# A change to a kernel

A Trainium2 kernel in raw Bass. Each change is traced through the code before it is run; then its result is given, and at the end why.

## The inputs

From the reference program:

~~~python
kernel_name = 'mk_cond_seq_d4_seqx_r4_a5e1bf'
~~~

The reference program's inputs, by name, type and shape:

~~~text
x: float32 [8, 512, 256]
cond_256: float32 [8, 64]
L0_cond_norm_w: float32 [256, 64]
L0_cond_up_w: float32 [2048, 256]
L0_cond_down_w: float32 [256, 1024]
L1_cond_Wd: float32 [128, 256]
L1_cond_bd: float32 [128]
L1_cond_Wu: float32 [256, 128]
L1_cond_bu: float32 [256]
L1_cond_Wdd: float32 [32768, 64]
L1_cond_bdd: float32 [32768]
L1_cond_Wdu: float32 [32768, 64]
L1_cond_bdu: float32 [32768]
L2_cond_attn_gamma_w: float32 [256, 64]
L2_cond_attn_beta_w: float32 [256, 64]
L2_cond_W_q: float32 [256, 256]
L2_cond_W_k: float32 [256, 256]
L2_cond_W_v: float32 [256, 256]
L2_cond_W_o: float32 [256, 256]
L2_cond_attn_alpha_w: float32 [256, 64]
L2_cond_ffn_gamma_w: float32 [256, 64]
L2_cond_ffn_beta_w: float32 [256, 64]
L2_cond_gate_w: float32 [1024, 256]
L2_cond_hidden_w: float32 [1024, 256]
L2_cond_out_w: float32 [256, 1024]
L2_cond_out_b: float32 [256]
L2_cond_ffn_alpha_w: float32 [256, 64]
L3_cond_weight: float32 [256]
L3_cond_bias: float32 [256]
L3_cond_lin_w: float32 [256, 64]
L3_cond_lin_b: float32 [256]
~~~

## The kernel

This version passes the check below. Parts that the changes do not touch are left out, as marked.

~~~python
from contextlib import ExitStack
import concourse.bass as bass
from concourse import mybir
F32 = mybir.dt.float32
F32R = mybir.dt.float32r
BF16 = mybir.dt.bfloat16
ACT = mybir.ActivationFunctionType
ALU = mybir.AluOpType
AX = mybir.AxisListType.X
P = 128
NB, L, D = 8, 512, 256
KD = D // P
C = 64
FF = 1024
KF = FF // P
BN = 128
NH, DH = 16, 16
GH = 4
NG = NH // GH
KT = L // P
# ... lines 21 to 38 left out
ACT_LAST = {(0, 0): 3, (0, 3): 5, (0, 6): 10, (1, 3): 13, (1, 5): 15}
# ... lines 40 to 45 left out
def build(nc, x, xT, condT, cond_w, vec, up_wT, down_wT, gen_w, gen_base, gen_bias,
          wqT, wkT, wvT, woT, gate_wT, hid_wT, out_wT, outT):
    ctx = ExitStack()
    with ctx:
        names = [0]
        def sb(c, name, shape, dt=F32):
            names[0] += 1
            return c.enter_context(nc.sbuf_tensor(f"{name}_{names[0]}", shape, dt))
# ... lines 54 to 59 left out
        gen = sb(ctx, "gen", [P, NB, 512])
# ... lines 61 to 65 left out
        mean_w = sb(ctx, "mean_w", [P, P])
        eps6 = sb(ctx, "eps6", [P, 1])
        eps5 = sb(ctx, "eps5", [P, 1])
        shared = sb(ctx, "shared", [P, NB * KT * D])
# ... lines 70 to 80 left out
        max_dram = nc.dram_tensor("maxima", [NB, NG, MPARTS, BLK, P // BLK, BLK], F32, kind="Internal").ap()
        all_stages(nc, ExitStack(), sb, pb, sem, x, xT, condT, cond_w, vec, up_wT, down_wT,
                   gen_w, gen_base, gen_bias, xres, gen, cv, vecs, c3, w2, afob, mean_w, eps6, eps5,
                   shared, load_attention_weights, gen_dram,
                   qo_dram, ko_dram, den_dram, rec_dram, max_dram, b_wload, (gate_wT, hid_wT, out_wT), c_wload, outT)
def all_stages(nc, ctx, sb, pb, sem, x, xT, condT, cond_w, vec, up_wT, down_wT,
               gen_w, gen_base, gen_bias, xres, gen, cv, vecs, c3, w2, afob, mean_w, eps6, eps5,
               shared, load_attention_weights, gen_dram,
# ... lines 89 to 94 stand in the diff
        ssq = sb(ctx, "ssq", [P, NT])
        rms = sb(ctx, "rms", [P, NT])
        r0 = sb(ctx, "r0", [P, NT])
        amax = sb(ctx, "amax", [P, 1])
        asc = sb(ctx, "asc", [P, 1])
        arc = sb(ctx, "arc", [P, 1])
        deq = sb(ctx, "deq", [P, 4])
        wabs = sb(ctx, "wabs", [P, 1])
        wmean = sb(ctx, "wmean", [P, 1])
        wrec = sb(ctx, "wrec", [P, 1])
        wdq = sb(ctx, "wdq", [P, 1])
        tb = sb(ctx, "tb", [P, KD, NB])
        mx = [sb(ctx, f"mx{i}", [P, BLK]) for i in range(2)]
# ... lines 108 to 114 left out
        def at(name, shape, dtype=F32):
            size = 2 if dtype == BF16 else 4
            for n in shape[1:]:
                size *= n
            t = nc.alloc_sbuf_tensor_at(name, shape, dtype, offset=place[0])
            place[0] += size
            assert size % 32 == 0 and place[0] <= place[1]
            return t
# ... lines 123 to 146 left out
        tmp = at("tmp", [P, L])
# ... lines 148 to 156 left out
        up_hi = at("up_hi", [P, KD, 2 * FF], F32R)
        up_lo = at("up_lo", [P, KD, 2 * FF], F32R)
# ... lines 159 to 168 left out
        sq = at("sq", [P, D])
# ... lines 170 to 189 left out
        region(EARLY + 2 * RING, GH * KT * L * 4)
        ffn_hi[1] = at("ffn_hi1", [P, KD, L], F32R)
# ... lines 192 to 203 stand in the diff
        opk = at("opk", [P, KD, L])
        with ExitStack() as banks:
# ... lines 206 to 213 left out
        av_ps = pb(ctx, "av_ps", [P, L])
        misc = pb(ctx, "misc_ps", [P, L])
        fgate_ps = [mx_ps[n][:] for n in range(2)]
        fhid_ps = [st_ps[n][:, 0] for n in range(2)]
# ... lines 218 to 224 stand in the diff
            "wv av_zeroed minus vaug_ones raw_hi raw_lo setup "
            "x1_hi x1_lo g_hi g_lo l1d_ps dn_f dn_hi dn_lo l1u_ps x2 sqa addA suma_ps lna rn "
            "t h h_hi h_lo qk_ps qk_hi qk_lo qk0_out qk1_out v_ps vtmp vaug "
            "mx_zeroed mx_ready mx_free mT m_hi m_lo max_out "
            "st_ready exp av_step oaug oden0_out oden1_out opk0_in opk1_in dens_in lnd rcp rec_out den_in on on_hi on_lo op_ps x3 "
            "sqf addF sumf_ps lnf rf").split()}
        ring = [sem(ctx, f"b_ring{g}_loaded") for g in range(NG)]
# ... lines 232 to 238 stand in the diff
            return slice(c, c + 512)
# ... lines 240 to 243 left out
        def opening(step):
            order = [(j, i) for j in (-1, 0) for i in range(NH)]
            taken = [0]
            def upto(j, i):
                while taken[0] < len(order) and order[taken[0]] <= (j, i):
# ... lines 249 to 254 stand in the diff
            with eng.Fori(3, NB - 1) as j:
# ... lines 256 to 258 left out
        def wait(eng, name, count):
            if not (isinstance(count, int) and count <= 0):
                eng.wait_ge(S[name], count)
        def wait_apart(eng, name, count, held):
            if isinstance(count, int):
# ... lines 264 to 267 left out
        def one(ap, i):
            return ap[:, bass.ds(i, 1)]
        def x_of(b, k):
            return one(xres, b)[:, :, k].rearrange("p a t -> p (a t)")
        def x_all(b):
            return one(xres, b).rearrange("p a k t -> p (a k) t")
# ... lines 274 to 280 left out
        def normalise_heads(engine, eng, f):
# ... lines 282 to 284 left out
            engine.tensor_tensor(opk[:], opk[:], hf[:], ALU.mult).then_inc(S["on"], 1)
        def low_heads(engine, eng, f):
            wait(eng, "on_hi", f + 1)
            engine.tensor_tensor(m_lo[:], opk[:], m_hi[:].bitcast(F32), ALU.subtract).then_inc(S["on_lo"], 1)
# ... lines 289 to 298 left out
        stat = (av_ps, misc)
        halves = [(hh, slice(hh * L // 2, (hh + 1) * L // 2)) for hh in range(2)]
        def both(ap):
            return ap.unsqueeze(1).broadcast_to([P, KD, ap.shape[1]])
        def wait_ffn(eng, name, count):
            if not (isinstance(count, int) and count <= 0):
                eng.wait_ge(F[name], count)
# ... lines 306 to 316 left out
        def _(sp):
# ... lines 318 to 467 left out
            for b, par, makes, ends in batches(sp):
                if ends:
                    sp.wait_ge(F["fin"], KD * b)
                    sp.dma_start(outT[bass.ds(b - 1, 1)].rearrange("a (k p) t -> p (a k) t", p=P), x_all(b - 1)) \
                        .then_inc(F["stored"], 16)
            for hh, cs in halves:
                sp.wait_ge(F["fin"], KD * (NB + hh))
                sp.dma_start(outT[NB - 1].rearrange("(k p) t -> p k t", p=P)[:, :, cs], xres[:, NB - 1, :, cs]) \
                    .then_inc(F["stored"], 16)
            sp.wait_ge(F["stored"], 16 * (NB + 1))
        @block.gpsimd
        def _(pool):
            nc.gpsimd.memset(cond_diag[:], 0.0).then_inc(A["cond_zeroed"], 1)
            nc.gpsimd.memset(ones[:], 1.0).then_inc(A["consts"], 1)
# ... lines 482 to 493 stand in the diff
            def sub(out, a, b):
                return nc.gpsimd.tensor_tensor(out, a, b, ALU.subtract)
# ... lines 496 to 501 left out
            def step(j, has_a, has_p, has_b, has_f, i):
# ... lines 503 to 509 left out
                if i < KT and has_b:
                    wait(pool, "vtmp", 2 * b + i // 2 + 1)
                    wait_apart(pool, "av_step", 4 * (NG * b - 1) + i + 1, (S["mx_zeroed"], 2))
# ... lines 513 to 518 left out
                if i == 5 and has_a:
                    wait(pool, "x1_hi", a + 1)
                    sub(m_lo[:], x_all(a), m_hi[:].bitcast(F32)).then_inc(S["x1_lo"], 1)
                if i == 8 and has_a:
                    wait(pool, "dn_hi", a + 1)
                    sub(dn_lo, tmp[:], dn_hi.bitcast(F32)).then_inc(S["dn_lo"], 1)
# ... lines 525 to 528 left out
                if i == 12 and has_a:
                    wait(pool, "sqa", a + 1)
                    nc.gpsimd.tensor_tensor(tmp[:], hf[:, 0], hf[:, 1], ALU.add).then_inc(S["addA"], 1)
# ... lines 532 to 535 left out
                    nc.gpsimd.tensor_tensor(tmp[:], hf[:, 0], hf[:, 1], ALU.add).then_inc(S["addF"], 1)
# ... lines 537 to 539 left out
                if i == NH - 1 and has_a:
                    wait_apart(pool, "rn", a + 1, (S["mx_zeroed"], 2))
                    if has_f:
                        wait_apart(pool, "addF", f + 1, (S["mx_zeroed"], 2))
                    for k in range(KD):
                        nc.gpsimd.tensor_tensor(hf[:, k], x_of(a, k), rn[:], ALU.mult).then_inc(S["t"], 1)
# ... lines 546 to 558 left out
        def _(act):
# ... lines 560 to 565 left out
            def copy_cond(m0, m1):
                nc.scalar.activation(cv[:, m0:m1].rearrange("p m k b -> p (m k b)"),
                                     gen_ps[:, m0 * KD * NB:m1 * KD * NB], ACT.Copy).then_inc(A["cv"], 1)
            def up_high(n):
                act.wait_ge(A[f"up{n}_loaded"], 16)
                nc.scalar.activation(up_hi[:, :, up_cols(n)], up_raw[:, :, up_cols(n)], ACT.Copy) \
                    .then_inc(A["up_hi"], 1)
            def squares(n0, n1):
                for n in range(n0, n1):
                    if n:
                        act.wait_ge(A["sq_chain"], n)
                    nc.scalar.activation(sq[:], xtok[:, n // KT, n % KT], ACT.Square,
                                         accum_out=ssq[:, n:n + 1]).then_inc(A["sq_chain"], 1)
            def roots(n0, n1):
                act.wait_ge(A["sq_chain"], n1)
# ... lines 581 to 586 stand in the diff
            act.wait_ge(A["xs_f"], 1)
            nc.scalar.activation(xs_hi[0][:], xs_f[:], ACT.Copy).then_inc(A["xs_hi"], 1)
# ... lines 589 to 601 left out
            def evac_qT(n):
# ... lines 603 to 605 left out
                nc.scalar.activation(qT[:], qT_ps[:], ACT.Copy).then_inc(A["qT"], 1)
            def evac_x1T(n, b, t):
                act.wait_ge(A["x1T_ps"], n + 1)
                nc.scalar.activation(xres[:, bass.ds(b, 1), :, t * P:(t + 1) * P]
                                     .rearrange("p a k t -> p (a k) t"),
                                     x1T_ps[:, :, 0:P], ACT.Copy).then_inc(A["x1T"], 1)
            def store_round(cc, r):
                act.wait_ge(A["gen_ps"], ROUNDS * cc + r + 1)
                if not (isinstance(cc, int) and cc == 0):
                    act.wait_ge(A[f"gen{r}_stored"], 64 * cc)
                nc.scalar.activation(gen_out[r][:], gen_ps[:], ACT.Copy).then_inc(A["gen"], 1)
                act.wait_ge(A["gen"], ROUNDS * cc + r + 1)
                for ct in range(4):
                    row = CROWS * cc + 2 * (4 * r + ct)
                    act.dma_start(gen_dram[:, :, bass.ds(row, 2), :].rearrange("h b p n -> (h b) (p n)"),
                                  gen_out[r][32 * ct:32 * ct + 2 * NB, :]).then_inc(A[f"gen{r}_stored"], 16)
            raw = shared
            def high_weights(names):
                act.wait_ge(wload, 64)
                for w in names:
                    n = "qko".index(w)
                    nc.scalar.activation(w_hi[w][:].rearrange("p k n -> p (k n)"), raw[:, n * 512:(n + 1) * 512],
                                         ACT.Copy).then_inc(S["raw_hi"], 1)
            def copy(out, in_):
                return nc.scalar.activation(out, in_, ACT.Copy)
            def evac_heads(b, g):
                wait(act, "av_step", 4 * (NG * b + g + 1))
                wait(act, f"opk{g % 2}_in", 64 * (2 * b + g // 2))
                wait(act, f"oden{g % 2}_out", 16 * (2 * b + g // 2))
                copy(oaug[g % 2][:], av_ps[:]).then_inc(S["oaug"], 1)
            def log_mean(out, ps, ready, count, name):
                wait(act, ready, count)
                nc.scalar.activation(out, ps, ACT.Ln, bias=eps6[:]).then_inc(S[name], 1)
# ... lines 639 to 644 stand in the diff
                    for k in range(KD):
                        wait(act, "t", KD * p + k + 1)
# ... lines 647 to 649 left out
                if 2 <= i < 6 and has_p:
# ... lines 651 to 655 left out
                    copy(stage[m % 2][:, 0], misc[:]).then_inc(S["qk_hi"], 1)
                if i == 5 and has_a:
                    wait(act, "qk_ps", 4 * a)
                    copy(m_hi[:], x_all(a)).then_inc(S["x1_hi"], 1)
                if i in (6, 7) and has_p:
# ... lines 661 to 663 left out
                    copy(vtmp[:, 2 * u:2 * u + 2].rearrange("p t n -> p (t n)"), misc[:]).then_inc(S["vtmp"], 1)
                if i == 8 and has_a:
                    wait(act, "l1d_ps", a + 1)
                    nc.scalar.activation(tmp[:], misc[:], ACT.Relu, bias=vecs[:, V_BD, 0:1]) \
                        .then_inc(S["dn_f"], 1)
                    wait(act, "dn_f", a + 1)
# ... lines 670 to 685 stand in the diff
                    if i % GH == 0:
                        wait(act, "av_step", 4 * (NG * b + g - 1))
                    if isinstance(b, int) and b == 0 and i == 0:
# ... lines 689 to 693 left out
                if i == 5 and has_f:
# ... lines 695 to 702 left out
                if i == 1 and has_a:
                    act.wait_ge(A["gend"], a + 1 if isinstance(a, int) else NB)
                    wait(act, "l1u_ps", 2 * a)
                    copy(g_hi[:], one(gen, a).rearrange("p a n -> p (a n)")).then_inc(S["g_hi"], 1)
                if i == 14 and has_a:
                    root(rn[:], a + 1, "lna", "rn")
                if i == 11 and has_a:
                    if has_f:
# ... lines 711 to 717 stand in the diff
                    nc.scalar.activation(hf[:], x_all(f), ACT.Square).then_inc(S["sqf"], 1)
                if i == 3 and has_f:
# ... lines 720 to 723 left out
            for i in range(NB // 2):
                first, last = i == 0, i == NB // 2 - 1
                for c in range(2):
                    for t in range(KT):
# ... lines 728 to 743 left out
                        if t == 1 and not (last and c):
                            act.wait_ge(A["xs_f"], 2 * i + c + 2)
                            nc.scalar.activation(xs_hi[1 - c][:], xs_f[:], ACT.Copy).then_inc(A["xs_hi"], 1)
# ... lines 747 to 756 left out
                        if n == 19:
                            high_weights("o")
                            nc.scalar.activation(wv[:].rearrange("p k n -> p (k n)"), raw[:, 3 * KD * D:4 * KD * D],
                                                 ACT.Copy).then_inc(S["wv"], 1)
# ... lines 761 to 773 left out
            for b, par, makes, ends in batches(act):
                for f in range(KF):
                    n = KF * b + f
                    if makes:
                        wait_ffn(act, "gate_done", n + 1)
                        wait_ffn(act, "pf", n - 1)
                        nc.scalar.activation(silu[f % 2], fgate_ps[f % 2], ACT.Silu).then_inc(F["silu"], 1)
# ... lines 781 to 790 stand in the diff
                        nc.scalar.activation(p_hi[f % 4][:], p_f, ACT.Copy).then_inc(F["p_hi"], 1)
                    if f == 2 and makes:
                        for k in range(KD):
                            wait_ffn(act, "t", KD * b + k + 1)
                            nc.scalar.activation(x_of(b, k), x_of(b, k), ACT.Identity,
                                                 bias=afob[:, k, bass.ds(b, 1)]).then_inc(F["xb"], 1)
# ... lines 797 to 803 stand in the diff
                    if f == 7 and ends:
                        wait_ffn(act, "e", b)
                        for k in range(KD):
                            nc.scalar.activation(x_of(b - 1, k), d[:, k], ACT.Identity, scale=w2[:, k:k + 1],
                                                 bias=c3[:, k, bass.ds(b - 1, 1)]).then_inc(F["fin"], 1)
            for hh, cs in halves:
                wait_ffn(act, "d", NB + hh)
# ... lines 811 to 817 stand in the diff
            for hh, cs in halves:
                wait_ffn(act, "e", NB + hh)
                for k in range(KD):
                    nc.scalar.activation(xres[:, NB - 1, k, cs], d[:, k, cs], ACT.Identity, scale=w2[:, k:k + 1],
                                         bias=c3[:, k, NB - 1:NB]).then_inc(F["fin"], 1)
        @block.vector
        def _(dve):
            def scaled_x(b):
                if isinstance(b, int):
# ... lines 827 to 838 left out
            def low_x(b, par):
# ... lines 840 to 842 left out
                nc.vector.tensor_tensor(xs_lo[par][:], xs_f[:], xs_hi[par][:].bitcast(F32),
                                        ALU.subtract).then_inc(A["xs"], 1)
            nc.vector.memset(gen_ps[:], 0.0).then_inc(A["gen_zeroed"], 1)
            dve.wait_ge(A["cv"], 1)
            nc.vector.tensor_scalar(cv[:, C_NORM], cv[:, C_NORM], 1.0, None, ALU.add).then_inc(A["c3"], 1)
            dve.wait_ge(A["c3"], 1)
            scaled_x(0)
            for n in range(4):
                dve.wait_ge(A["up_hi"], n + 1)
                nc.vector.tensor_tensor(up_lo[:, :, up_cols(n)], up_raw[:, :, up_cols(n)],
                                        up_hi[:, :, up_cols(n)].bitcast(F32), ALU.subtract).then_inc(A["up_lo"], 1)
# ... lines 854 to 866 left out
            nc.vector.tensor_scalar(wdq[:], wmean[:], 1.0 / 127.0, None, ALU.mult).then_inc(A["wq_chain"], 1)
# ... lines 868 to 891 left out
            def residual(n, b, t):
# ... lines 893 to 895 left out
                nc.vector.scalar_tensor_tensor(
                    out=x1[:], in0=y_ps[:, 0:D], scalar=deq[:, t:t + 1],
                    in1=xtok[:, bass.ds(b, 1), t].rearrange("p a d -> p (a d)"),
                    op0=ALU.mult, op1=ALU.add).then_inc(A["x1"], 1)
            def generated(b):
                if b == 0:
                    dve.wait_ge(A["gen_loaded"], 32)
                nc.vector.scalar_tensor_tensor(out=gen[:, b], in0=gen[:, b], scalar=0.1, in1=base[:],
                                               op0=ALU.mult, op1=ALU.add).then_inc(A["gend"], 1)
# ... lines 905 to 909 left out
            def step(j, has_a, has_p, has_b, has_f, i):
# ... lines 911 to 921 left out
                if 2 <= i < 6 and has_p:
                    m = i - 2
                    wait(dve, "qk_hi", 4 * p + m + 1)
                    nc.vector.tensor_tensor(stage[m % 2][:, 1], misc[:], stage[m % 2][:, 0].bitcast(F32),
                                            ALU.subtract).then_inc(S["qk_lo"], 1)
                if i in (10, 11) and has_a:
                    k = i - 10
                    wait(dve, "l1u_ps", KD * a + k + 1)
# ... lines 930 to 937 stand in the diff
                                                   op0=ALU.mult, op1=ALU.add).then_inc(S["x3"], 1)
                take_maxima(range(early, KT))
                if has_max(i, has_p, has_b) and split_group(i) is not None:
                    mb, h = head_of(j, i)
                    turn_max(NG * mb + split_group(i), split_group(i))
            upto = opening(step)
            dve.wait_ge(S["mx_zeroed"], 2)
            for i in range(NB // 2):
                first, last = i == 0, i == NB // 2 - 1
                for c in range(2):
                    for t in range(KT):
# ... lines 949 to 970 left out
                        nc.vector.tensor_scalar(asc[:], arc[:], 127.0, None, ALU.mult).then_inc(A["qchain"], 1)
# ... lines 972 to 997 left out
            nc.vector.memset(av_ps[:], 0.0).then_inc(S["av_zeroed"], 1)
            def normalise(b, par, stage):
                if stage == 0:
                    wait(dve, "rf", b + 1)
                    for k in range(KD):
                        nc.vector.scalar_tensor_tensor(out=tn[:, k], in0=x_of(b, k),
                                                       scalar=cv[:, C_GF, k, bass.ds(b, 1)],
                                                       in1=gen[:, bass.ds(b, 1)].rearrange("p a n -> p (a n)"),
                                                       op0=ALU.mult, op1=ALU.mult).then_inc(F["t"], 1)
                if stage == 1:
                    for k in range(KD):
                        wait_ffn(dve, "t", KD * b + k + 1)
                        nc.vector.tensor_scalar(ffn_hi[par][:, k], tn[:, k], cv[:, C_BF, k, bass.ds(b, 1)], None,
                                                ALU.add).then_inc(F["h"], 1)
                if stage == 2:
                    for k in range(KD):
                        wait_ffn(dve, "h", 2 * KD * b + k + 1)
                        nc.vector.scalar_tensor_tensor(out=ffn_lo[par][:, k], in0=tn[:, k],
                                                       scalar=cv[:, C_BF, k, bass.ds(b, 1)],
                                                       in1=ffn_hi[par][:, k].bitcast(F32),
                                                       op0=ALU.add, op1=ALU.subtract).then_inc(F["h"], 1)
            def split_weights(n):
                src, hi, lo = piece(*PIECES[n])
                if n < 4:
                    wait(dve, "st_ready", 2 * (NH * (NB - 1) + GH * 2))
                else:
                    wait(dve, "st_ready", 2 * NH * NB)
                dve.wait_ge(ffn_loaded[PIECES[n][0]], 16)
                nc.vector.tensor_copy(hi, src).then_inc(F["w_hi"], 1)
                wait_ffn(dve, "w_hi", n + 1)
                nc.vector.tensor_tensor(lo, src, hi.bitcast(F32), ALU.subtract).then_inc(F["w_lo"], 1)
            for turn in iterations(dve):
# ... lines 1030 to 1038 stand in the diff
                            normalise(0, 0, 1)
                            normalise(0, 0, 2)
            for n in (4, 5):
                split_weights(n)
            for b, par, makes, ends in batches(dve):
                for f in range(KF):
                    n = KF * b + f
                    if isinstance(b, int) and (b, f) in DVE_LAST:
                        step(*ending, DVE_LAST[b, f])
                    if makes:
                        wait_ffn(dve, "hid_done", n + 1)
                        wait_ffn(dve, "silu", n + 1)
# ... lines 1051 to 1056 stand in the diff
                            .then_inc(F["p_lo"], 1)
                    if f == 1 and ends:
                        wait_ffn(dve, "out_step", KF * b)
                        for k in range(KD):
                            wait_ffn(dve, "xb", KD * (b - 1) + k + 1)
                            nc.vector.scalar_tensor_tensor(out=x_of(b - 1, k), in0=fout_ps[k],
# ... lines 1063 to 1081 stand in the diff
                wait_ffn(dve, "out_step", KF * NB)
                for k in range(KD):
                    wait_ffn(dve, "xb", KD * (NB - 1) + k + 1)
                    nc.vector.scalar_tensor_tensor(out=xres[:, NB - 1, k, cs], in0=fout_ps[k][:, cs],
                                                   scalar=cv[:, C_AF, k, NB - 1:NB],
                                                   in1=xres[:, NB - 1, k, cs], op0=ALU.mult, op1=ALU.add) \
# ... lines 1088 to 1102 stand in the diff
        @block.tensor
        def _(pe):
# ... lines 1105 to 1115 left out
            def setup_products():
# ... lines 1117 to 1120 left out
                pe.wait_ge(A["down_abs"], 1)
                pe.wait_ge(A["consts"], 4)
                nc.tensor.matmul(gen_ps[:, 256:257], ones[:], wabs[:], start=True, stop=True) \
                    .then_inc(A["wsum"], 1)
            def up(ps, col, par, t, split=None):
                for half in range(2):
                    if split is not None:
                        pe.wait_ge(A["up_lo"], split + half)
# ... lines 1129 to 1157 left out
            def generate(cc, r, c):
                if r == 0:
                    pe.wait_ge(A[f"chunk{c}_loaded"], 16 * (cc // 2 + 1))
                if isinstance(cc, int) and cc == 0 and r == 0:
                    pe.wait_ge(A["wq_chain"], 1)
                else:
                    pe.wait_ge(A["gen"], ROUNDS * cc + r)
# ... lines 1165 to 1170 left out
            def take_misc(name_after, count_after):
                for use in free:
                    wait(pe, *use)
                free[:] = [(name_after, count_after)]
            def product(out, stat, mov, ks):
                steps = [(k, s, m) for k in ks for s, m in hi_lo_passes(stat, mov)]
                for n, (k, s, m) in enumerate(steps):
                    ins = nc.tensor.matmul(out, s(k), m(k), start=n == 0, stop=n == len(steps) - 1)
                return ins
# ... lines 1180 to 1185 stand in the diff
                r = h % 2 * HALF
# ... lines 1187 to 1189 left out
            def step(j, has_a, has_p, has_b, has_f, i):
                a, p, b, f = j + 1, j, j - 1, j - 2
                if i == 0 and not isinstance(j, int):
                    free[:] = [("lnf", j - 2)]
                elif i == 0 and j == NB - 1:
                    free[:] = [("lnf", j - 2)]
                if isinstance(j, int) and (j, i) == (-1, 7):
                    pe.wait_ge(A["gen"], ROUNDS * NCHUNK)
# ... lines 1198 to 1216 left out
                def weigh_values():
# ... lines 1218 to 1220 left out
                    if kt == 0:
                        wait(pe, "exp", 2 * GH * (G + 1))
                        wait(pe, "oaug", G)
# ... lines 1224 to 1267 left out
                if i == 7 and has_a:
                    take_misc("dn_f", a + 1)
                    wait(pe, "x1_lo", a + 1)
                    wait(pe, "g_lo", a + 1)
                    product(misc[:], (lambda k: g_hi[:, k * P:(k + 1) * P], lambda k: g_lo[:, k * P:(k + 1) * P]),
                            moving, range(KD)).then_inc(S["l1d_ps"], 1)
                if i in (9, 10) and has_a:
                    k0 = i - 9
                    take_misc("x2", KD * a + k0 + 1)
                    wait(pe, "dn_lo", a + 1)
# ... lines 1278 to 1285 stand in the diff
                        .then_inc(S["op_ps"], 1)
                if i == 13 and has_a:
# ... lines 1288 to 1297 stand in the diff
                first = i == 0
                for c in range(2):
                    for t in range(KT):
# ... lines 1301 to 1304 left out
                        if not first or u:
# ... lines 1306 to 1312 stand in the diff
                            down(n - 2)
# ... lines 1314 to 1362 left out
            for b, par, makes, ends in batches(pe):
                rows = (lambda k: ffn_hi[par][:, k], lambda k: ffn_lo[par][:, k])
                for f in range(KF):
# ... lines 1366 to 1371 stand in the diff
                    if makes:
                        wait_ffn(pe, "pf", n - 1)
# ... lines 1374 to 1387 stand in the diff
                        if isinstance(b, int) and b == 0 and g in (0, KF // 2):
                            wait_ffn(pe, "w_lo", 5 if g == 0 else 6)
                        if f == 2:
                            wait_ffn(pe, "x4", KD * b)
                        for k in range(KD):
                            ins = ffn_product(fout_ps[k], (lambda _: out_hi[2 * g // KF][:, g % (KF // 2), k * P:(k + 1) * P],
                                                         lambda _: out_lo[:, g, k * P:(k + 1) * P]),
# ... lines 1395 to 1400 stand in the diff
                    ins = ffn_product(fout_ps[k], (lambda _: out_hi[1][:, g - KF // 2, k * P:(k + 1) * P],
                                                   lambda _: out_lo[:, g, k * P:(k + 1) * P]),
                                      (lambda _: p_hi[g % 4][:], lambda _: p_lo[g % 4][:]), range(1),
# ... lines 1404 to 1414 stand in the diff
    from concourse.bass_utils import run_bass_kernel_spmd
# ... lines 1416 to 1428 left out
    def both(wd, wu):
        return np.concatenate([wd.reshape(BN, KD, P).transpose(2, 1, 0).reshape(P, KD * BN),
                               wu.reshape(D, BN).T], axis=1)
# ... lines 1432 to 1448 left out
~~~

## The check

Each version is built for the chip and then run in the instruction-level simulator with its race detector on. The run must end, and the outputs must be finite and agree with the reference within bounds. A version can fail by a data race, a semaphore race, a deadlock, NaN or inf, wrong values, a read of memory that it has not written, or a refusal by the build. The simulator fills memory that was never written with NaN and refuses most reads of bytes that still belong to an earlier tile.

## Change 1, to the kernel above

~~~diff
--- before.py
+++ after.py
@@ -89,6 +89,7 @@
                qo_dram, ko_dram, den_dram, rec_dram, max_dram, wload, ffn_weights, ffn_loaded, outT):
     with ctx:
         cond_diag = sb(ctx, "cond_diag", [P, 2, NB])
+        mean_r = sb(ctx, "mean_r", [P, P], F32R)
         ident = sb(ctx, "ident", [P, P])
         ident_b = sb(ctx, "ident_b", [P, P], BF16)
         ones = sb(ctx, "ones", [P, P])
@@ -192,12 +193,14 @@
         ffn_lo[1] = at("ffn_lo1", [P, KD, L], F32R)
         p_hi = [at(f"p_hi{i}", [P, L], F32R) for i in range(4)]
         p_lo = [at(f"p_lo{i}", [P, L], F32R) for i in range(4)]
-        d = at("d", [P, KD, L])
-        fsq = at("fsq", [P, KD, L])
+        sum_hi = at("sum_hi", [P, L], F32R)
+        sum_lo = at("sum_lo", [P, L], F32R)
         silu = [shared[:, n * L:(n + 1) * L] for n in range(2)]
         p_f = shared[:, 2 * L:3 * L]
         xsum = shared[:, 3 * L:4 * L]
         rstd = shared[:, 4 * L:5 * L]
+        d = shared[:, 5 * L:7 * L].rearrange("p (k t) -> p k t", k=KD)
+        fsq = shared[:, 7 * L:9 * L].rearrange("p (k t) -> p k t", k=KD)
         region(EARLY + 2 * RING + GH * KT * L * 4, EARLY + LATE - (EARLY + 2 * RING + GH * KT * L * 4))
         vaug = at("vaug", [P, KT, NH, DH + 1])
         oaug = [at(f"oaug{i}", [P, L]) for i in range(2)]
@@ -218,7 +221,7 @@
         fout_ps = [st_ps[n][:, 1] for n in range(2)]
         A = {n: sem(ctx, "a_" + n) for n in (
             "up0_loaded up1_loaded up2_loaded up3_loaded down_loaded norm_loaded small_loaded cond_zeroed cond_loaded xT0_loaded xT1_loaded x0_loaded xT_loaded x_loaded "
-            "chunk0_loaded chunk1_loaded base_loaded consts ident up_hi up_lo down_abs wsum wq_chain down_q "
+            "chunk0_loaded chunk1_loaded base_loaded consts up_hi up_lo down_abs wsum wq_chain down_q "
             "cond_ps cv cvx c3 sq_chain ssq r0sq r0 xs_f xs_hi xs gate_done gelu val_done h qchain q "
             "qT_ps qT down x1 x1T_ps x1T gen_zeroed gen_ps gen gen0_stored gen1_stored gen_loaded gend basev").split()}
         S = {n: sem(ctx, "b_" + n) for n in (
@@ -232,7 +235,7 @@
         mrow = [sem(ctx, f"b_mrow{g}_loaded") for g in range(NG)]
         F = {n: sem(ctx, "c_" + n) for n in (
             "w_hi w_lo t h gate_done silu hid_done pf p_hi p_lo out_step "
-            "xb x4 xsum mean d sq sqsum var ln rstd e fin stored").split()}
+            "xb x4 added sum_hi sum_lo stat d sq ln rstd e fin stored").split()}
         block = ctx.enter_context(nc.Block())
         def up_cols(n):
             c = (n + 2) % 4 * 512
@@ -249,6 +252,8 @@
                     step(*flags(order[taken[0]][0]), order[taken[0]][1])
                     taken[0] += 1
             return upto
+        def behind(j):
+            return 2 if isinstance(j, int) and j == NB else 0
         def iterations(eng):
             for j in (1, 2):
                 yield flags(j)
@@ -482,12 +487,12 @@
             nc.gpsimd.memset(mean_w[:], 1.0 / D).then_inc(A["consts"], 1)
             nc.gpsimd.memset(eps6[:], 1e-6).then_inc(A["consts"], 1)
             nc.gpsimd.memset(eps5[:], 1e-5).then_inc(A["consts"], 1)
-            nc.gpsimd.memset(ident[:], 0.0).then_inc(A["ident"], 1)
-            nc.gpsimd.memset(ident_b[:], 0.0).then_inc(A["ident"], 1)
-            pool.wait_ge(A["ident"], 2)
+            nc.gpsimd.memset(ident[:], 0.0).then_inc(A["consts"], 1)
+            nc.gpsimd.memset(ident_b[:], 0.0).then_inc(A["consts"], 1)
+            pool.wait_ge(A["consts"], 6)
             for m in (ident, ident_b):
                 nc.gpsimd.affine_select(out=m[:], in_=m[:], compare_op=ALU.not_equal, fill=1.0, base=0,
-                                        pattern=[[-1, P]], channel_multiplier=1).then_inc(A["ident"], 1)
+                                        pattern=[[-1, P]], channel_multiplier=1).then_inc(A["consts"], 1)
             nc.gpsimd.memset(dens[:], -1.0).then_inc(S["minus"], 1)
             for m in mx:
                 nc.gpsimd.memset(m[:], 0.0).then_inc(S["mx_zeroed"], 1)
@@ -581,6 +586,8 @@
                 act.wait_ge(A["consts"], 4)
                 nc.scalar.activation(rms[:, n0:n1], ssq[:, n0:n1], ACT.Sqrt,
                                      bias=eps6[:], scale=1.0 / D).then_inc(A["r0sq"], 1)
+            act.wait_ge(A["consts"], 2)
+            nc.scalar.activation(mean_r[:], mean_w[:], ACT.Copy)
             act.wait_ge(A["cond_ps"], 1)
             copy_cond(0, 1)
             up_high(0)
@@ -639,6 +646,9 @@
             def root(out, count, ln_name, name):
                 wait_apart(act, ln_name, count, (S["raw_hi"], 3))
                 nc.scalar.activation(out, out, ACT.Exp, scale=-0.5).then_inc(S[name], 1)
+            def inverse_root(f):
+                log_mean(one(gen, f).rearrange("p a n -> p (a n)"), misc[:], "sumf_ps", f + 1, "lnf")
+                root(one(gen, f).rearrange("p a n -> p (a n)"), f + 1, "lnf", "rf")
             def step(j, has_a, has_p, has_b, has_f, i):
                 a, p, b, f = j + 1, j, j - 1, j - 2
                 if i == 0 and has_p:
@@ -670,16 +680,15 @@
                     if has_p:
                         wait(act, "qk0_out", 16 * STORES * 2 * (p + 1))
                     copy(dn_hi, tmp[:]).then_inc(S["dn_hi"], 1)
-                if i == 10 and has_f:
+                if i == 10 + behind(j) and has_f:
                     wait(act, "on", f + 1)
                     copy(m_hi[:], opk[:]).then_inc(S["on_hi"], 1)
                 if i == 14 and isinstance(j, int) and j < 1:
                     nc.scalar.preload_act_table_set("natural_log_exp_and_others")
                 if i == 14 and has_a:
                     log_mean(rn[:], misc[:], "suma_ps", a + 1, "lna")
-                if i == 15 and has_f:
-                    log_mean(one(gen, f).rearrange("p a n -> p (a n)"), misc[:], "sumf_ps", f + 1, "lnf")
-                    root(one(gen, f).rearrange("p a n -> p (a n)"), f + 1, "lnf", "rf")
+                if i == 15 and has_f and not behind(j):
+                    inverse_root(f)
                 if has_b:
                     h = NH * b + i
                     g = i // GH
@@ -711,7 +720,7 @@
                         wait(act, "on", f + 1)
                     wait_apart(act, "x2", KD * (a + 1), (S["raw_hi"], 3))
                     nc.scalar.activation(hf[:], x_all(a), ACT.Square).then_inc(S["sqa"], 1)
-                if i == 13 and has_f:
+                if i == 13 + behind(j) and has_f:
                     wait(act, "x3", KD * (f + 1))
                     if has_a:
                         wait(act, "addA", a + 1)
@@ -781,10 +790,15 @@
                     if isinstance(b, int) and (b, f) in ACT_LAST:
                         if ACT_LAST[b, f] in (5, 15):
                             nc.scalar.preload_act_table_set("natural_log_exp_and_others")
+                        if ACT_LAST[b, f] == 5:
+                            inverse_root(NB - 2)
                         step(*ending, ACT_LAST[b, f])
+                    if f in (2, 5) and ends:
+                        wait_ffn(act, "added", 2 * b - 1 + f // 5)
+                        nc.scalar.activation(sum_hi[:], xsum, ACT.Copy).then_inc(F["sum_hi"], 1)
                     if f == 4 and ends:
                         wait_ffn(act, "d", b)
-                        nc.scalar.activation(fsq[:], d[:], ACT.Square).then_inc(F["sq"], 1)
+                        nc.scalar.activation(fsq, d, ACT.Square).then_inc(F["sq"], 1)
                     if makes:
                         wait_ffn(act, "pf", n + 1)
                         wait_ffn(act, "out_step", n - 3)
@@ -797,7 +811,7 @@
                     if f == 4 and ends:
                         if not (isinstance(b, int) and b == 1):
                             nc.scalar.preload_act_table_set("natural_log_exp_and_others")
-                        wait_ffn(act, "var", b)
+                        wait_ffn(act, "stat", 2 * b)
                         nc.scalar.activation(rstd, av_ps[:], ACT.Ln, bias=eps5[:]).then_inc(F["ln"], 1)
                         wait_ffn(act, "ln", b)
                         nc.scalar.activation(rstd, rstd, ACT.Exp, scale=-0.5).then_inc(F["rstd"], 1)
@@ -811,7 +825,7 @@
                 nc.scalar.activation(fsq[:, :, cs], d[:, :, cs], ACT.Square).then_inc(F["sq"], 1)
             nc.scalar.preload_act_table_set("natural_log_exp_and_others")
             for hh, cs in halves:
-                wait_ffn(act, "var", NB + hh)
+                wait_ffn(act, "stat", 2 * NB + 1 + hh)
                 nc.scalar.activation(rstd[:, cs], stat[hh][:, cs], ACT.Ln, bias=eps5[:]).then_inc(F["ln"], 1)
                 wait_ffn(act, "ln", NB + hh)
                 nc.scalar.activation(rstd[:, cs], rstd[:, cs], ACT.Exp, scale=-0.5).then_inc(F["rstd"], 1)
@@ -930,8 +944,8 @@
                     nc.vector.scalar_tensor_tensor(out=x_of(a, k), in0=misc[:],
                                                    scalar=vecs[:, V_BU, k:k + 1], in1=x_of(a, k),
                                                    op0=ALU.add, op1=ALU.add).then_inc(S["x2"], 1)
-                if i in (12, 13) and has_f:
-                    k = i - 12
+                if i - behind(j) in (12, 13) and has_f:
+                    k = i - behind(j) - 12
                     wait(dve, "op_ps", KD * f + k + 1)
                     nc.vector.scalar_tensor_tensor(out=x_of(f, k), in0=misc[:],
                                                    scalar=cv[:, C_AA, k, bass.ds(f, 1)], in1=x_of(f, k),
@@ -1030,9 +1044,9 @@
                 for i in range(NH):
                     step(*turn, i)
                     if isinstance(turn[0], int) and turn[0] == NB:
-                        for n in {11: (0, 1), 12: (2,), 13: (3,)}.get(i, ()):
-                            split_weights(n)
-                        if i == 14:
+                        if 9 <= i < 13:
+                            split_weights(i - 9)
+                        if i == 13:
                             wait(dve, "st_ready", 2 * (NH * (NB - 1) + GH * 3))
                             wait(dve, "vaug", KT * NB)
                             normalise(0, 0, 0)
@@ -1051,6 +1065,11 @@
                         wait_ffn(dve, "p_lo", n)
                         nc.vector.tensor_tensor(p_f, fhid_ps[f % 2], silu[f % 2], ALU.mult) \
                             .then_inc(F["pf"], 1)
+                    if f in (2, 5) and ends:
+                        wait_ffn(dve, "sum_hi", 2 * b - 1 + f // 5)
+                        nc.vector.tensor_tensor(sum_lo[:], xsum, sum_hi[:].bitcast(F32), ALU.subtract) \
+                            .then_inc(F["sum_lo"], 1)
+                    if makes:
                         wait_ffn(dve, "p_hi", n + 1)
                         wait_ffn(dve, "pf", n + 1)
                         nc.vector.tensor_tensor(p_lo[f % 4][:], p_f, p_hi[f % 4][:].bitcast(F32), ALU.subtract) \
@@ -1063,19 +1082,19 @@
                                                            scalar=cv[:, C_AF, k, bass.ds(b - 1, 1)],
                                                            in1=x_of(b - 1, k), op0=ALU.mult, op1=ALU.add) \
                                 .then_inc(F["x4"], 1)
-                    if f == 2 and ends:
+                    if f == 1 and ends:
                         wait_ffn(dve, "x4", KD * b)
                         nc.vector.tensor_tensor(xsum, x_of(b - 1, 0), x_of(b - 1, 1), ALU.add) \
-                            .then_inc(F["xsum"], 1)
+                            .then_inc(F["added"], 1)
                     if f == 3 and ends:
-                        wait_ffn(dve, "mean", b)
-                        nc.vector.tensor_tensor(d[:], x_all(b - 1), both(av_ps[:]), ALU.subtract).then_inc(F["d"], 1)
+                        wait_ffn(dve, "stat", 2 * b - 1)
+                        nc.vector.tensor_tensor(d, x_all(b - 1), both(av_ps[:]), ALU.subtract).then_inc(F["d"], 1)
                     if f == 4 and ends:
                         wait_ffn(dve, "sq", b)
-                        nc.vector.tensor_tensor(xsum, fsq[:, 0], fsq[:, 1], ALU.add).then_inc(F["sqsum"], 1)
+                        nc.vector.tensor_tensor(xsum, fsq[:, 0], fsq[:, 1], ALU.add).then_inc(F["added"], 1)
                     if f == 6 and ends:
                         wait_ffn(dve, "rstd", b)
-                        nc.vector.tensor_tensor(d[:], d[:], both(rstd), ALU.mult).then_inc(F["e"], 1)
+                        nc.vector.tensor_tensor(d, d, both(rstd), ALU.mult).then_inc(F["e"], 1)
                     if f in (2, 4, 5) and not (isinstance(b, int) and b == NB - 1):
                         normalise(b + 1, 1 - par, (2, 4, 5).index(f))
             for hh, cs in halves:
@@ -1088,15 +1107,15 @@
                         .then_inc(F["x4"], 1)
                 wait_ffn(dve, "x4", KD * (NB + hh))
                 nc.vector.tensor_tensor(xsum[:, cs], xres[:, NB - 1, 0, cs], xres[:, NB - 1, 1, cs], ALU.add) \
-                    .then_inc(F["xsum"], 1)
+                    .then_inc(F["added"], 1)
             wait_ffn(dve, "fin", KD * (NB - 1))
             for hh, cs in halves:
-                wait_ffn(dve, "mean", NB + hh)
+                wait_ffn(dve, "stat", 2 * NB - 1 + hh)
                 nc.vector.tensor_tensor(d[:, :, cs], xres[:, NB - 1, :, cs], both(stat[hh][:, cs]), ALU.subtract) \
                     .then_inc(F["d"], 1)
             for hh, cs in halves:
                 wait_ffn(dve, "sq", NB + hh)
-                nc.vector.tensor_tensor(xsum[:, cs], fsq[:, 0, cs], fsq[:, 1, cs], ALU.add).then_inc(F["sqsum"], 1)
+                nc.vector.tensor_tensor(xsum[:, cs], fsq[:, 0, cs], fsq[:, 1, cs], ALU.add).then_inc(F["added"], 1)
             for hh, cs in halves:
                 wait_ffn(dve, "rstd", NB + hh)
                 nc.vector.tensor_tensor(d[:, :, cs], d[:, :, cs], both(rstd[:, cs]), ALU.mult).then_inc(F["e"], 1)
@@ -1180,6 +1199,10 @@
             def cut(t, c0, n):
                 return lambda k: t[:, k, c0:c0 + n]
             moving = (cut(m_hi, 0, L), cut(m_lo, 0, L))
+            def mean_square(f):
+                take_misc("lnf", f + 1)
+                wait(pe, "addF", f + 1)
+                nc.tensor.matmul(misc[:], mean_w[:], tmp[:], start=True, stop=True).then_inc(S["sumf_ps"], 1)
             def max_scores(mb, h, qt):
                 n = KT * (NH * mb + h) + qt
                 wait(pe, "mx_free", n - 1)
@@ -1278,8 +1301,8 @@
                     o = KD * P + k0 * P
                     product(misc[:], (lambda k: g_hi[:, o:o + P], lambda k: g_lo[:, o:o + P]),
                             (lambda k: dn_hi, lambda k: dn_lo), range(1)).then_inc(S["l1u_ps"], 1)
-                if i in (11, 12) and has_f:
-                    k0 = i - 11
+                if i - behind(j) in (11, 12) and has_f:
+                    k0 = i - behind(j) - 11
                     take_misc("x3", KD * f + k0 + 1)
                     wait(pe, "on_lo", f + 1)
                     product(misc[:], (cut(w_hi["o"], k0 * P, P), cut(w_lo["o"], k0 * P, P)), moving, range(KD)) \
@@ -1288,10 +1311,8 @@
                     take_misc("lna", a + 1)
                     wait(pe, "addA", a + 1)
                     nc.tensor.matmul(misc[:], mean_w[:], tmp[:], start=True, stop=True).then_inc(S["suma_ps"], 1)
-                if i == 14 and has_f:
-                    take_misc("lnf", f + 1)
-                    wait(pe, "addF", f + 1)
-                    nc.tensor.matmul(misc[:], mean_w[:], tmp[:], start=True, stop=True).then_inc(S["sumf_ps"], 1)
+                if i == 14 and has_f and not behind(j):
+                    mean_square(f)
             upto = opening(step)
             free[:] = []
             for i in range(NB // 2):
@@ -1306,7 +1327,7 @@
                             pe.wait_ge(A["gelu"], n)
                         up(gate_ps, FF, c, t, 1 if first and not u else None).then_inc(A["gate_done"], 1)
                         if first and u == 0:
-                            pe.wait_ge(A["ident"], 4)
+                            pe.wait_ge(A["consts"], 8)
                         if first and u == 1:
                             pe.wait_ge(A["down_q"], 1)
                         if not first or u >= 2:
@@ -1366,6 +1387,8 @@
                     n = KF * b + f
                     if makes and not (isinstance(b, int) and n < 2):
                         gate(b, f, rows)
+                    if isinstance(b, int) and (b, f) == (0, 2):
+                        mean_square(NB - 2)
                     if isinstance(b, int) and (b, f) in PE_LAST:
                         for i in PE_LAST[b, f]:
                             step(*ending, i)
@@ -1374,14 +1397,6 @@
                         ffn_product(fhid_ps[f % 2], (lambda k: hid_hi[:, k, f * P:(f + 1) * P],
                                                    lambda k: hid_lo[:, k, f * P:(f + 1) * P]),
                                 rows, range(KD)).then_inc(F["hid_done"], 1)
-                    if f == 3 and ends:
-                        if isinstance(b, int) and b == 1:
-                            wait(pe, "oaug", NG * NB)
-                        wait_ffn(pe, "xsum", b)
-                        nc.tensor.matmul(av_ps[:], mean_w[:], xsum, start=True, stop=True).then_inc(F["mean"], 1)
-                    if f == 5 and ends:
-                        wait_ffn(pe, "sqsum", b)
-                        nc.tensor.matmul(av_ps[:], mean_w[:], xsum, start=True, stop=True).then_inc(F["var"], 1)
                     if makes and f >= 2 or ends and f < 2:
                         g = (f - 2) % KF
                         wait_ffn(pe, "p_lo", n - 1)
@@ -1395,6 +1410,13 @@
                                           (lambda _: p_hi[g % 4][:], lambda _: p_lo[g % 4][:]), range(1),
                                           g == 0, g == KF - 1)
                         ins.then_inc(F["out_step"], 1)
+                    if f in (2, 5) and ends:
+                        if isinstance(b, int) and b == 1:
+                            wait(pe, "oaug", NG * NB)
+                        wait_ffn(pe, "sum_lo", 2 * b - 1 + f // 5)
+                        nc.tensor.matmul(av_ps[:], mean_r[:], sum_lo[:], start=True, stop=False)
+                        nc.tensor.matmul(av_ps[:], mean_r[:], sum_hi[:], start=False, stop=True) \
+                            .then_inc(F["stat"], 1)
             for g in (KF - 2, KF - 1):
                 wait_ffn(pe, "p_lo", KF * (NB - 1) + g + 1)
                 for k in range(KD):
@@ -1404,11 +1426,11 @@
                                       False, g == KF - 1)
                 ins.then_inc(F["out_step"], 1)
             for hh, cs in halves:
-                wait_ffn(pe, "xsum", NB + hh)
-                nc.tensor.matmul(stat[hh][:, cs], mean_w[:], xsum[:, cs], start=True, stop=True)                     .then_inc(F["mean"], 1)
+                wait_ffn(pe, "added", 2 * NB - 1 + hh)
+                nc.tensor.matmul(stat[hh][:, cs], mean_w[:], xsum[:, cs], start=True, stop=True)                     .then_inc(F["stat"], 1)
             for hh, cs in halves:
-                wait_ffn(pe, "sqsum", NB + hh)
-                nc.tensor.matmul(stat[hh][:, cs], mean_w[:], xsum[:, cs], start=True, stop=True)                     .then_inc(F["var"], 1)
+                wait_ffn(pe, "added", 2 * NB + 1 + hh)
+                nc.tensor.matmul(stat[hh][:, cs], mean_w[:], xsum[:, cs], start=True, stop=True)                     .then_inc(F["stat"], 1)
 def kernel(**inputs):
     import numpy as np
     from concourse import bacc
~~~

### Trace

1. Hunks in order.
 - `mean_r`, F32R [P,P], 512 bytes per partition.
 - In the 32 KiB region, `d` and `fsq` give way to `sum_hi`, `sum_lo` (F32R [P,L]). `d` and `fsq` become views of `shared`, columns 2560 to 4608.
 - `A["ident"]` is dropped and its increments go to `A["consts"]`; PE waits for 8.
 - `F`: `xsum`/`sqsum` merge into `added`, `mean`/`var` into `stat`; `sum_hi`, `sum_lo` are new.
 - `behind(j)` is 2 for j == NB. It moves `on_hi`, `op_ps`, `x3` and the `sqf` square two steps later there.
 - ACT writes `mean_r` after `consts` 2, without an increment.
 - `inverse_root` and `mean_square` leave step 15/14 of turn NB for FFN batch 0.
 - `split_weights` moves to i = 9 to 12, `normalise(0, 0, 0)` to i == 13.
 - FFN loop: ACT makes `sum_hi`, DVE `sum_lo`, both at f in (2, 5). PE issues two F32R matmuls into `av_ps` there.
 - DVE's xsum add moves from f == 2 to f == 1. Tail counts are renumbered.

2. Space and bytes.
 - The region is GH*KT*L*4 = 4*4*512*4 = 32768 bytes. Before: `ffn_hi1` 4096, `ffn_lo1` 4096, `p_hi` 8192, `p_lo` 8192, `d` 4096, `fsq` 4096, exactly 32768. After: 24576 + 2*2048 = 28672. It fits.
 - `shared` has 8*4*256 = 8192 columns, and `fsq` ends at 9*512 = 4608. In bounds, clear of `rstd` (2048 to 2560).
 - Could older contents of `shared` still be in use there? The first write of `d` is DVE's at b = 1, f == 3, after `split_weights(4)`, `(5)` on the same engine. Where the piece sources lie is left out, so this stays with the unseen lines.

3. Constants. Pool increments `consts` for `ones` 1, `mean_w` 2, `eps6` 3, `eps5` 4, `ident` 5, `ident_b` 6, then two selects make 8. `pool.wait_ge(A["consts"], 6)` covers both memsets, and PE's 8 covers both selects. ACT's wait for 2 covers `mean_w`. The older waits for 4 still mean the first four memsets. Consistent.

4. Is `mean_r` ordered before PE reads it? It has no increment of its own. PE waits for `sum_lo`, which DVE makes after `sum_hi`, which ACT makes much later than `mean_r`. The PSUM page of the Trainium skill says ScalarE's queue is strict FIFO and that an engine-attached increment fires on completion. So the chain ACT, DVE, PE orders it. The operands are all F32R, and 1/256 is a power of two, so nothing is lost in `mean_r`.

5. Turn NB with `behind`. ACT `on_hi` at 12, PE `op_ps` at 13 and 14, DVE `x3` at 14 and 15, ACT square at 15: each stays after its producer's step. `mean_square(NB - 2)` on PE at (0, 2) needs `addF`; `inverse_root(NB - 2)` precedes ACT step 5, at (0, 3) by `ACT_LAST`. PE reaches (0, 2) needing `pf` n-1 = 1 and gate buffers that ACT's f = 0 and 1 release, so ACT at f = 3 can be served. The pool lines with the matching low half are left out.

6. Counts of `added` and `stat`. Batch b with `ends` gives two of each: b = 1 gives 1 and 2, b = 4 gives 7 and 8, b = 7 gives 13 and 14. `2 * b - 1 + f // 5` is 2b-1 at f = 2 and 2b at f = 5. In the tail, xsum gives 15, 16 (waits 2*NB-1+hh) and squares 17, 18 (waits 2*NB+1+hh). All agree. The numbers are right, so the remaining question is program order on each engine.

7. First statistic at b = 1 (n = 8 + f).
 - DVE f = 1: `x4`, then `added` = 1.
 - ACT f = 2: after its SiLU, waits `added` 1 and makes `sum_hi` = 1.
 - DVE f = 2: after `pf`, waits `sum_hi` 1 and makes `sum_lo` = 1.
 - PE f = 2: waits `sum_lo` 1, issues two matmuls, `stat` = 1.
 - DVE f = 3: `wait_ffn(dve, "stat", 2 * b - 1)` = 1, makes `d`.
 Nobody waits on something behind itself. This round completes.

8. Second statistic at b = 1.
 - ACT f = 4, first block: `wait_ffn(act, "d", b)`, then `fsq`, `sq` = 1.
 - DVE f = 4: waits `sq` 1, writes xsum, `added` = 2.
 - ACT f = 4, later block of the same iteration: `if f == 4 and ends:` then `wait_ffn(act, "stat", 2 * b)`, that is `stat` >= 2, before the Ln into `rstd`.
 Who gives `stat` its second increment? PE at f = 5, after `wait_ffn(pe, "sum_lo", 2 * b - 1 + f // 5)` = 2. The second `sum_lo` comes from DVE at f = 5, after `wait_ffn(dve, "sum_hi", ...)` = 2. The second `sum_hi` comes only from ACT's `if f in (2, 5) and ends:` block, at f = 5.
 ACT's f = 5 iteration lies behind its own f = 4 wait in one instruction stream. So ACT waits for PE, PE for DVE, DVE for ACT's later instruction.

9. Could anything else lift the counts? `sum_hi` has one increment site in the printed code, giving 1 from f = 2 at b = 1. `stat` has only the PE block in the loop and the tail matmuls, which come after the loop on PE. Neither can run early. Before the change PE took `sqsum` straight from DVE's f == 4 add and needed nothing from ACT's f = 5, so the f == 4 wait was harmless; the new split put an ACT product between. The preload before that wait changes nothing.

10. Where do the engines stop? ACT at b = 1, f = 4 on `stat` 2. DVE at f = 5 cannot get past `wait_ffn(dve, "silu", n + 1)` either, as ACT's SiLU for f = 5 is also behind. PE then stalls by its f = 5 stat wait at the latest. `fin` and `stored` never reach their counts, so SP waits too.

11. Weighing. Space, constants, `mean_r` and the counts hold on the printed lines; `shared`'s older contents and the pool's low half rest on unseen lines. The cycle of step 8 depends on no timing and is met in the first batch that ends another. The forecast is a run that does not end: deadlock.

Verdict before the run: it deadlocks (chance of passing: 3 in 100).

### Result

The version deadlocked.

~~~text
DeadlockException: Deadlock detected!
simulate(): machine quiescent with 43 timeline(s) still parked — deadlock:
  core 0 I-10309: parked on SemWait { wait: SyncWait { sync_type: semaphore, id: 246, ant_name: Some("c_sum_lo"), wait_mode: sem_ge_imm, wait_value: Some(2), wait_reg: None }, receive_overhead_ns: 29 }
  core 0 I-10329
~~~

## Trying a fix

Step 8 found this. The visible `c_sum_lo` wait for 2 is PE's at b = 1, f = 5; the message is cut there. A repair can put ACT's `stat` wait after its f = 5 `sum_hi`, yet before DVE's f = 6 `rstd` wait needs it.

~~~diff
--- before.py
+++ after.py
@@ -809,5 +809,5 @@
                             nc.scalar.activation(x_of(b, k), x_of(b, k), ACT.Identity,
                                                  bias=afob[:, k, bass.ds(b, 1)]).then_inc(F["xb"], 1)
-                    if f == 4 and ends:
+                    if f == 5 and ends:
                         if not (isinstance(b, int) and b == 1):
                             nc.scalar.preload_act_table_set("natural_log_exp_and_others")
~~~

At f = 5 ACT issues `sum_hi` before it waits for `stat`; DVE's `sum_lo` precedes its `p_hi` wait, so PE can finish. `rstd` is ready for DVE at f = 6, and no count or byte changes. The risk is ACT's ending step 15 at (1, 5), ahead of `sum_hi`: it needs `sumf_ps`, whose PE place in `PE_LAST` is unseen. A place after (1, 5) would close another cycle. Older contents of `shared` remain a smaller risk. Chance of passing: 83 in 100.

The patched version passed the check.

The patched version ran to its end and stayed within bounds, but not on a chip; that cures the cycle. The Ln and Exp into `rstd` are issued one iteration later, so their place beside the other f = 4 work is given up; the split stays whole. The forecast's risk at (1, 5) guessed at left-out lines, `PE_LAST` and `ending`; no deadlock arose there.

## Why change 1 failed

One engine runs its list in order, so a wait may not stand ahead of that engine's own contribution to the awaited result. This follows from the printed instruction streams.

Before the change `wait_ffn(act, "var", b)` stood at the same place harmlessly: PE took `sqsum` directly from DVE's f == 4 add, with no later ACT product in between. The waits are real semaphore waits, so a chip would hang too (not run).

The trace in hindsight. Step 8 decided it, and step 10's added `silu` stop holds: DVE waits there for 14 at n = 13. The counts 15 to 18 in step 6 and the 28672 bytes in step 2 recount correctly.

Step 5 says that each moved part "stays after its producer's step"; ACT's square at 15 shares its step with DVE's second `x3`, and the `x3` wait orders the two. Step 10 speaks of PE's "f = 5 stat wait"; what PE waits for there is `sum_lo`, before it gives `stat`.

Another false detail is step 5's "PE reaches (0, 2) needing `pf` n-1 = 1". `wait_ffn(pe, "pf", n - 1)` stands after `mean_square(NB - 2)`, so the printed `pf` wait before it is f = 1's, with count 0. Its gate-buffer remark guesses at left-out lines.

The doubts on `shared` and the pool's low half were left open because they rest on such lines. The patched version keeps both and passed, which settles them for the simulator only.

To carry over. When a change gives an engine a new part in making a result, recheck every wait on that result in that engine's own stream: a wait must stand after each of the engine's contributions that its count depends on.
